# A change to a kernel

A Trainium2 kernel in raw Bass. Each change is traced through the code before it is run; then its result is given, and at the end why.

## The inputs

From the reference program:

~~~python
kernel_name = 'mk_gnn_preln_d1_gnn_r64_6adb9f'
_drawn_inputs = setup_inputs
def setup_inputs(seed: int=0):
    np.random.seed(seed)
    _w = jnp.asarray
    def _rec_inputs():
        import jax
        import jax.numpy as jnp
        _gk = jax.random.key(seed)
        x = -0.000202 + 1 * jax.random.normal(jax.random.fold_in(_gk, 1), (50000, 128), jnp.float32)
        src = jax.random.randint(jax.random.fold_in(_gk, 2), (12500,), 0, 50000, jnp.int32)
        dst = jax.random.randint(jax.random.fold_in(_gk, 3), (12500,), 0, 50000, jnp.int32)
        _o = jnp.argsort(dst, stable=True)
        src = src[_o]
        dst = dst[_o]
        return (x, src, dst)
    x, src, dst = _rec_inputs()
    def _L0_gnn_setup():
        import jax, jax.numpy as jnp
        import numpy as np
        N, E, D_IN, H, D_OUT = (50000, 25000, 128, 512, 128)
        def _gin_agg(x, edge_index):
            src, dst = (edge_index[0], edge_index[1])
            return x + jax.ops.segment_sum(x[src], dst, num_segments=N)
        key = jax.random.key(seed)
        ks = jax.random.split(key, 10)
        feature = jax.random.normal(ks[0], (N, D_IN), dtype=jnp.float32)
        edge_index = jax.random.randint(ks[1], (2, E), 0, N, dtype=jnp.int64)
        def lin(k, fan_in, fan_out):
            kw, kb = jax.random.split(k)
            bound = 1.0 / np.sqrt(fan_in)
            w = jax.random.uniform(kw, (fan_in, fan_out), jnp.float32, -bound, bound)
            b = jax.random.uniform(kb, (fan_out,), jnp.float32, -bound, bound)
            return (w, b)
        w1, b1 = lin(ks[2], D_IN, H)
        w2, b2 = lin(ks[3], H, H)
        w3, b3 = lin(ks[4], H, H)
        w4, b4 = lin(ks[5], H, D_OUT)
        return {'feature': feature, 'edge_index': edge_index, 'w1': w1, 'b1': b1, 'w2': w2, 'b2': b2, 'w3': w3, 'b3': b3, 'w4': w4, 'b4': b4}
    _L0_gnn_all = _L0_gnn_setup()
    _L0_gnn_in = {k: v for k, v in _L0_gnn_all.items() if k in ('w1', 'b1', 'w2', 'b2', 'w3', 'b3', 'w4', 'b4')}
    del _L0_gnn_all
    return {'x': x, 'src': src, 'dst': dst, 'L0_gnn_w1': _L0_gnn_in['w1'], 'L0_gnn_b1': _L0_gnn_in['b1'], 'L0_gnn_w2': _L0_gnn_in['w2'], 'L0_gnn_b2': _L0_gnn_in['b2'], 'L0_gnn_w3': _L0_gnn_in['w3'], 'L0_gnn_b3': _L0_gnn_in['b3'], 'L0_gnn_w4': _L0_gnn_in['w4'], 'L0_gnn_b4': _L0_gnn_in['b4']}
def setup_inputs(seed=0):
    import zlib
    import numpy as np
    out = dict(_drawn_inputs(seed))
    spreads = {}
    factors = {'L0_gnn_b1': 8.0, 'L0_gnn_b2': 7.789, 'L0_gnn_b3': 5.893}
    for name, (base, spread) in spreads.items():
        noise = np.random.default_rng([zlib.crc32(name.encode()), seed]).standard_normal(out[name].shape)
        drawn = base * np.exp(spread * noise) if base else spread * noise
        out[name] = jnp.asarray(drawn.astype(out[name].dtype))
    for name, factor in factors.items():
        out[name] = (out[name] * factor).astype(out[name].dtype)
    return out
~~~

## The kernel

This version passes the check below. Parts that the changes do not touch are left out, as marked.

~~~python
from contextlib import ExitStack
import concourse.bass as bass
from concourse import mybir
P = 128
ROWS = 512
SUB = ROWS // P
EPS = 1e-5
F32 = mybir.dt.float32
F32R = mybir.dt.float32r
I32 = mybir.dt.int32
ALU = mybir.AluOpType
ACT = mybir.ActivationFunctionType
def wait(engine, sem, value):
    if isinstance(value, int) and value <= 0:
        return
    engine.wait_ge(sem, value)
def gnn_kernel(nc, x, src, dst, w1, b1, w2, b2, w3, b3, w4, b4, out):
    N, D = x.shape
    E = src.shape[0]
    H = w1.shape[1]
    KC = H // P
    T = -(-N // ROWS)
    TE = -(-E // P)
    TE2 = TE + TE % 2
    TE4 = (TE + 2 + 3) // 4 * 4
    LAST_E = E - (TE - 1) * P
# ... lines 27 to 33 stand in the diff
    AHEAD = ZERO_FIRST - FIRST
    LOOP1 = LOOP0 + (ZERO_LATE - AHEAD - LOOP0) // 2 * 2
    assert D == P and H % P == 0 and SUB == KC == 4 and TE4 <= P and T >= 16 and TE4 >= 20
    assert SUM_ROWS % ROWS == 0 and E0 <= LEAD and AHEAD >= E0 + 3 + LEAD and LOOP1 <= TE2 - (E0 + 4)
    assert LOOP0 + 2 <= LOOP1 <= T - 3 and TE2 + LAG <= T + E0 + 3 and (TE2 - E0) % 2 == 0
# ... lines 39 to 44 stand in the diff
    with ctx:
        def sb(name, shape, dt=F32):
            return ctx.enter_context(nc.sbuf_tensor(name, shape, dt))
        def sem(name):
            return ctx.enter_context(nc.semaphore(name))
        w_hi = {n: sb(f"w{n}_hi", [P, s], F32R) for n, s in ((1, H), (2, KC * H), (3, KC * H), (4, KC * D))}
        w_lo = {n: sb(f"w{n}_lo", [P, s], F32R) for n, s in ((1, H), (2, KC * H), (3, KC * H), (4, KC * D))}
        NB = 3 * KC + 1
        b_nat = sb("b_nat", [NB, P])
# ... lines 54 to 64 stand in the diff
        agg_in = sb("agg_in", [P, 2, SUB * D])
        h0 = sb("h0", [P, 2, SUB * D])
# ... lines 67 to 70 left out
        ex2 = sb("ex2", [P, 2, ROWS])
        h2 = sb("h2", [P, 2, ROWS])
        h2_hi = sb("h2_hi", [P, 2, KC, ROWS], F32R)
        h2_lo = sb("h2_lo", [P, 2, KC, ROWS], F32R)
        z_out = sb("z_out", [P, 2, SUB * H])
# ... lines 76 to 78 left out
        x_res = sb("x_res", [P, 2, SUB * D])
# ... lines 80 to 83 left out
        key_all = sb("key_all", [P, TE4])
        win_all = sb("win_all", [P, TE4])
        edge_no = sb("edge_no", [P, TE4])
        src_f = sb("src_f", [P, TE4])
        src_all = sb("src_all", [P, TE4], I32)
# ... lines 89 to 94 stand in the diff
        general = sb("general", [P, 1])
        general_i = sb("general_i", [P, 1], I32)
# ... lines 97 to 101 left out
        dst_f = sb("dst_f", [P, TE4])
        from_f = sb("from_f", [P, TE4])
# ... lines 104 to 114 stand in the diff
        e_h_hi = sb("e_h_hi", [P, 2, D], F32R)
        e_h_lo = sb("e_h_lo", [P, 2, D], F32R)
        e_sum = sb("e_sum", [P, 2, D])
# ... lines 118 to 138 stand in the diff
        edges_loaded, consts_loaded = sem("edges_loaded"), sem("consts_loaded")
        w_loaded = {n: sem(f"w{n}_loaded") for n in range(1, 5)}
        biases_loaded, bias_tr, b_cols_ready = sem("biases_loaded"), sem("bias_tr"), sem("b_cols_ready")
        pool_const = sem("pool_const")
        w_split, w_low = sem("w_split"), sem("w_low")
        setup = sem("setup")
        edge_tr, rows_stored, shifted = sem("edge_tr"), sem("rows_stored"), sem("shifted")
        rep_nat_ready, rep_tr, rep_ready = sem("rep_nat_ready"), sem("rep_tr"), sem("rep_ready")
# ... lines 147 to 162 left out
        z_stored = [sem(f"z_stored{q}") for q in range(2)]
        out_stored = [sem(f"out_stored{q}") for q in range(2)]
# ... lines 165 to 171 left out
        zT_ps, r3_ready, a3_hi_ready, a3_lo_ready = sem("zT_ps"), sem("r3_ready"), sem("a3_hi_ready"), sem("a3_lo_ready")
        l4_ps, oT_ready, o_ps, out_ready = sem("l4_ps"), sem("oT_ready"), sem("o_ps"), sem("out_ready")
        waited = sem("waited")
        c_zeroed = sem("c_zeroed")
# ... lines 176 to 190 stand in the diff
        def node_rows(table, n):
            base = N - ROWS if isinstance(n, int) and n == T - 1 else n * ROWS
            return table[bass.ds(base, ROWS), :].rearrange("(p j) f -> p (j f)", j=SUB)
        def filled(n, q):
            return 8 * (n - q) + 16
# ... lines 196 to 207 left out
        def edges_all(engine, first, rest, unrolled=False):
# ... lines 209 to 231 left out
                body(o)
# ... lines 233 to 250 stand in the diff
        def each_tile(engine, body):
            body(0)
# ... lines 253 to 259 stand in the diff
                             zeros[:, None, 0:H].broadcast_to([P, SUM_ROWS // P, H])).then_inc(c_zeroed, 16)
                def key_load(o):
                    sp.wait_ge(c_idx, o + 1)
# ... lines 263 to 331 stand in the diff
                def add(o):
                    act.wait_ge(c_gathered, 16 * (o + 1))
                    act.activation(g_hi[0], g_in[0], ACT.Copy).then_inc(c_hi, 1)
                    act.wait_ge(c_ps, o + 1)
# ... lines 336 to 410 stand in the diff
            with pe.If(general_case > 0):
                def add(o):
                    pe.wait_ge(c_eq, o + 1)
                    pe.wait_ge(c_lo, o + 1)
                    pe.matmul(Y[0][:, :], e_eq[:, 0, 0, :], g_hi[0], start=True, stop=False)
# ... lines 416 to 444 stand in the diff
        @block.sync
        def _(sp):
            sp.wait_ge(pool_const, 2)
# ... lines 448 to 499 left out
            def load_res(n, q):
                wait(sp, out_stored[q], filled(n, q) - 16)
                sp.dma_start(x_res[:, q, :], node_rows(x, n)).then_inc(res_loaded[q], 16)
            def store_out(n, q):
                sp.wait_ge(out_ready, n + 1)
# ... lines 505 to 510 stand in the diff
                edge_part(sp, general_case, zero_and_load, i + E0 + 4, q)
                if exists(i - 2):
                    store_z(i - 2, q)
                if exists(i + 4) and not (isinstance(i, int) and i + 4 < 2):
                    load_x(i + 4, q)
                if exists(i - 2):
                    load_res(i - 2, q)
                if exists(i + 3):
# ... lines 519 to 526 stand in the diff
                .then_inc(pool_const, 1)
            pool.memset(nat_i[0:TE4, 1, :], 0).then_inc(pool_const, 1)
            pool.memset(zeros[:, :], 0.0).then_inc(pool_const, 1)
# ... lines 530 to 539 stand in the diff
            pool.iota(lane_col[:, :], pattern=[[0, 1]], base=TRASH, channel_multiplier=1).then_inc(pool_const, 1)
            pool.iota(lane_nat[0:TE4, :], pattern=[[1, P]], base=TRASH, channel_multiplier=0).then_inc(pool_const, 1)
            pool.iota(iota_nat[0:TE4, :], pattern=[[1, P]], base=0, channel_multiplier=P).then_inc(pool_const, 1)
            pool.iota(iota_col[:, :], pattern=[[P, TE4]], base=0, channel_multiplier=1).then_inc(pool_const, 1)
            pool.memset(half_neg[:, :], -0.5).then_inc(pool_const, 1)
            def gather(o, q):
# ... lines 546 to 584 left out
            def gather_general(o, q):
# ... lines 586 to 591 stand in the diff
                pool.tensor_tensor(rstd[:, q, :], mv[:, q, :, 1], half_neg[:, 0:SUB], ALU.pow).then_inc(root_ready, 1)
            def node_add(n, q):
                pool.wait_ge(h0_ready, n + 1)
                pool.wait_ge(agg_loaded[q], filled(n, q))
                pool.tensor_tensor(agg_in[:, q, :], agg_in[:, q, :], h0[:, q, :], ALU.add).then_inc(h1_ready, 1)
# ... lines 597 to 600 left out
            def step(i, q, edges):
                o = i + E0 + 3
                if exists(i + 2):
                    node_add(i + 2, q)
                if exists(i):
                    low_h2(i, 0, q)
                if exists(i + 3):
                    node_root(i + 3, 1 - q)
                if edges and E0 <= o - 1 < TE2:
                    scatter_zeroed(o - 1, q)
                if exists(i):
                    low_h2(i, 1, q)
                if edges and E0 <= o < TE2:
                    inverse_root(o, 1 - q)
                if exists(i):
                    low_h2(i, 2, q)
# ... lines 617 to 628 stand in the diff
                if n == 1:
                    act.dma_start(w_raw[n], table).then_inc(w_loaded[n], 16)
# ... lines 631 to 636 left out
            for at, table in ((0, b1), (KC, b2), (2 * KC, b3), (3 * KC, b4)):
                rows = table.shape[0] // P
# ... lines 639 to 641 left out
            act.dma_start(agg_table[0:ZERO_FIRST * ROWS, :].rearrange("(p r j) f -> p r (j f)", p=P, j=SUB),
                          zeros[:, None, :].broadcast_to([P, ZERO_FIRST, ROWS])).then_inc(agg_zeroed, 16)
            late = SUM_ROWS - ZERO_LATE * ROWS
            act.dma_start(agg_table[ZERO_LATE * ROWS:SUM_ROWS, :].rearrange("(p r j) f -> p r (j f)", p=P, j=SUB),
# ... lines 646 to 653 stand in the diff
                act.activation(e_h[:, q, :], e_x[:, q, :], ACT.Relu, bias=e_rstd[:, q, 1:2], scale=e_rstd[:, q, 0:1])\
# ... lines 655 to 657 left out
                act.activation(e_h_hi[:, q, :], e_h[:, q, :], ACT.Copy).then_inc(e_hi_ready, 1)
# ... lines 659 to 712 left out
            def step(i, q):
                if isinstance(i, int) and i == FIRST:
                    act.wait_ge(b_cols_ready, 1)
                o = i + E0 + 3
                for c in range(KC):
                    if c == 1 and exists(i - 3):
                        bias_4(i - 3)
                    if exists(i + 1):
                        relu_1(i + 1, c)
                        upper_1(i + 1, c, 1 - q)
                    if c == 2:
                        if exists(i + 2):
                            upper_hT(i + 2, q)
                        edge_part(act, general_case, edge_h, o, 1 - q)
                    if c == 3 and exists(i + 3):
                        norm(i + 3, 1 - q, 0)
                    if exists(i):
                        bias_2(i, c)
                    if exists(i - 2):
                        relu_3(i - 2, c)
                    if exists(i):
                        exp_2(i, c)
                    if exists(i - 2):
                        upper_3(i - 2, c)
                    if exists(i):
                        upper_2(i, c, q)
                if exists(i + 3):
                    norm(i + 3, 1 - q, 1)
                edge_part(act, general_case, edge_sum, o, 1 - q)
# ... lines 742 to 744 left out
        def _(dve):
            chain = [0]
            def link(instruction):
# ... lines 748 to 754 stand in the diff
            link(dve.tensor_copy(nat[0:TE4, 0, :], nat_i[0:TE4, 0, :]))
# ... lines 756 to 778 left out
            dve.tensor_tensor(nat[0:TE4, 3, :], nat[0:TE4, 3, :], nat[0:TE4, 5, :], ALU.add).then_inc(rep_nat_ready, 1)
            dve.wait_ge(bad_sum, 1)
            link(dve.tensor_scalar(general[:, :], X[2][:, 1:2], 1.0, None, ALU.min))
# ... lines 782 to 787 stand in the diff
                dve.scalar_tensor_tensor(nat[0:TE4, 4, :], nat[0:TE4, 5, :], general[0:TE4, 0:1], nat[0:TE4, 0, :],
                                         ALU.mult, ALU.add).then_inc(window_ready, 1)
                link(dve.tensor_copy(win_all[:, :], iota_col[:, :]))
                link(dve.tensor_tensor(win_all[:, :], win_all[:, :], key_all[:, :], ALU.subtract))
                link(dve.scalar_tensor_tensor(win_all[:, :], win_all[:, :], general[:, 0:1], key_all[:, :],
                                              ALU.mult, ALU.add))
# ... lines 794 to 801 stand in the diff
                   .then_inc(w_low, 1)
# ... lines 803 to 904 left out
            def add_res(n, q):
# ... lines 906 to 913 stand in the diff
                for c in range(KC):
                    if exists(i + 1):
                        low_1(i + 1, c, 1 - q)
                    if c == 0 and exists(i + 3):
# ... lines 918 to 923 stand in the diff
                        edge_part(dve, general_case, edge_bias, o, 1 - q)
# ... lines 925 to 937 left out
                        low_3(i - 2, c)
# ... lines 939 to 945 stand in the diff
            def product(ps, left, right, ks):
                for k in range(ks):
                    for m, (a, b) in enumerate(PARTS):
                        last = pe.matmul(ps, left(a, k), right(b, k), start=(k == 0 and m == 0),
                                         stop=(k == ks - 1 and m == 2))
# ... lines 951 to 967 stand in the diff
                wait(pe, e_sum_ready, o)
                pe.matmul(HB[:, 0:D], e_eq[:, q, 0, :], e_h_hi[:, q, :], start=True, stop=False)
                pe.matmul(HB[:, 0:D], e_eq[:, q, 0, :], e_h_lo[:, q, :], start=False, stop=True).then_inc(e_summed, 1)
# ... lines 971 to 974 left out
            general_case = edges_all(pe, nothing, edge_step)
# ... lines 976 to 1029 left out
                def part(o, q):
                    wait(pe, out_ready, n + 1)
                    edge_step(o, q)
                return part
            def step(i, q):
                if isinstance(i, int) and i == FIRST:
                    pe.wait_ge(w_low, 4)
                for c in range(KC):
                    if exists(i + 1):
                        layer1(i + 1, c, 1 - q)
                    if exists(i):
                        layer2(i, c, q)
                    if exists(i - 2):
                        transpose_z(i - 2, c, q)
                    if exists(i - 1):
                        layer3(i - 1, c, 1 - q)
                    if c == 0 and exists(i - 3):
                        layer4(i - 3, 3)
                    if c > 0 and exists(i - 2):
                        layer4(i - 2, c - 1)
                    if c == 1 and exists(i + 2):
                        transpose_in(i + 2, q)
                    if c == 2 and exists(i - 3):
                        transpose_out(i - 3, i + 3 if exists(i + 2) else T)
                    if c == 3:
                        newest = min(i, T + 2) - 3 if isinstance(i, int) else i - 3
                        edge_part(pe, general_case, edge_product(newest), i + E0 + 3, 1 - q)
# ... lines 1057 to 1074 left out
~~~

## The check

Each version is built for the chip and then run in the instruction-level simulator with its race detector on. The run must end, and the outputs must be finite and agree with the reference within bounds. A version can fail by a data race, a semaphore race, a deadlock, NaN or inf, wrong values, a read of memory that it has not written, or a refusal by the build. The simulator fills memory that was never written with NaN and refuses most reads of bytes that still belong to an earlier tile.

## Change 1, to the kernel above

~~~diff
--- before.py
+++ after.py
@@ -27,7 +27,7 @@
     TRASH = N
     SUM_ROWS = -(-(N + P) // P) * P
     E0, LAG = 4, 2
-    FIRST, LOOP0 = -4, 4
+    FIRST, LOOP0 = -4, 6
     LEAD = 4
     ZERO_FIRST = 2 * LEAD
     ZERO_LATE = SUM_ROWS // ROWS - 2
@@ -39,6 +39,8 @@
     z_table = nc.dram_tensor("z_table", [N, H], F32).ap()
     z_sums = nc.dram_tensor("z_sums", [SUM_ROWS, H], F32).ap()
     agg_table = nc.dram_tensor("agg_table", [SUM_ROWS, D], F32).ap()
+    W = H + D
+    own_table = nc.dram_tensor("own_table", [(TE2 + 1) * P, W], F32).ap()
     key_rows = nc.dram_tensor("key_rows", [TE4 * P], F32).ap()
     win_rows = nc.dram_tensor("win_rows", [TE4 * P], F32).ap()
     ctx = ExitStack()
@@ -54,11 +56,11 @@
         b_cols = sb("b_cols", [P, NB])
         b1_col, b2_col, b3_col = (b_cols[:, k * KC:(k + 1) * KC] for k in range(3))
         b4_col = b_cols[:, 3 * KC:NB]
-        b3_row = sb("b3_row", [P, H])
-        b4_row = sb("b4_row", [P, D])
+        b34_row = sb("b34_row", [P, W])
         ident = sb("ident", [P, P])
         upper = sb("upper", [P, P])
         shift_up = sb("shift_up", [P, P])
+        shift_down = sb("shift_down", [P, P])
         ones = sb("ones", [P, P])
         zeros = sb("zeros", [P, ROWS])
         x_in = sb("x_in", [P, 2, SUB * D])
@@ -89,6 +91,7 @@
         dst_all = sb("dst_all", [P, TE4], I32)
         from_all = sb("from_all", [P, TE4], I32)
         rep_all = sb("rep_all", [P, TE4], I32)
+        out_all = sb("out_all", [P, TE4], I32)
         nat = sb("nat", [P, 6, P])
         nat_i = sb("nat_i", [P, 2, P], I32)
         bad = sb("bad", [P, 4])
@@ -104,11 +107,11 @@
         trash = sb("trash", [P, 1])
         e_key = sb("e_key", [P, 2])
         e_cnt = sb("e_cnt", [P, 3])
-        e_from = [sb(f"e_from{q}", [P, 1], I32) for q in range(4)]
-        e_dst = [sb(f"e_dst{q}", [P, 1], I32) for q in range(4)]
-        e_rep = [sb(f"e_rep{q}", [P, 1], I32) for q in range(4)]
+        e_from = sb("e_from", [P, 1], I32)
+        e_rep = sb("e_rep", [P, 1], I32)
         e_row = sb("e_row", [P, 4, P])
-        e_eq = sb("e_eq", [P, 2, 3, P], F32R)
+        e_eq = sb("e_eq", [P, 4, 2, P], F32R)
+        own = sb("own", [P, 2, W])
         e_junk = sb("e_junk", [P, P])
         e_x = sb("e_x", [P, 2, D])
         e_h = sb("e_h", [P, 2, D])
@@ -118,21 +121,19 @@
         e_bn = sb("e_bn", [P, 6])
         e_mv = sb("e_mv", [P, 2, 3])
         e_rstd = sb("e_rstd", [P, 2, 2])
-        g_in = [z_out[:, 1, r * H:(r + 1) * H] for r in range(4)]
+        g_in = [z_out[:, 0, r * H:(r + 1) * H] for r in range(4)]
         g_hi = [a1_hi[:, 0, r, :] for r in range(4)]
         g_lo = [a1_lo[:, 0, r, :] for r in range(4)]
-        f_z = [z_out[:, 0, r * H:(r + 1) * H] for r in range(4)]
+        f_z = [z_out[:, 1, r * H:(r + 1) * H] for r in range(4)]
         f_x = [x_in[:, 0, r * D:(r + 1) * D] for r in range(4)]
-        f_sum = [ex2[:, q, :] for q in range(2)]
         f_pre = [h2[:, q, :] for q in range(2)]
-        f_hi = [h2_hi[:, 0, q, :] for q in range(2)]
-        f_lo = [h2_lo[:, 0, q, :] for q in range(2)]
-        f_res = [h0[:, 0, q * D:(q + 1) * D] for q in range(2)]
-        f_out = [x_res[:, 0, q * D:(q + 1) * D] for q in range(2)]
+        f_hi = [h2_hi[:, 0, r, :] for r in range(4)]
+        f_lo = [h2_lo[:, 0, r, :] for r in range(4)]
+        f_out = [x_res[:, 0, r * D:(r + 1) * D] for r in range(4)]
         c_tot = agg_in[:, 0, :]
         w_raw = {1: x_res[:, 0, :], 2: z_out[:, 0, :], 3: z_out[:, 1, :], 4: x_res[:, 1, :]}
         banks = [ctx.enter_context(nc.psum_tensor(f"bank{i}", [P, 512], F32)) for i in range(8)]
-        X, Y, HB, OB = banks[0:4], banks[4:6], banks[6], banks[7]
+        X, Y, O, HB, OB = banks[0:4], banks[4:6], banks[6:8], banks[6], banks[7]
         ZTB, Z = banks[1], banks[2:4]
         def L1B(n, c):
             return X[c] if isinstance(n, int) and n == 0 else X[0]
@@ -176,15 +177,17 @@
         c_idx, c_row, c_gathered, c_done = sem("c_idx"), sem("c_row"), sem("c_gathered"), sem("c_done")
         c_link, c_eq, c_hi, c_lo, c_ps, c_sum = (sem("c_link"), sem("c_eq"), sem("c_hi"), sem("c_lo"), sem("c_ps"),
                                                  sem("c_sum"))
-        t_idx, t_xidx, t_ridx = sem("t_idx"), sem("t_xidx"), sem("t_ridx")
+        tables_ready, own_added = sem("tables_ready"), sem("own_added")
+        own_got = [sem(f"own_got{q}") for q in range(2)]
+        own_stored = [sem(f"own_stored{q}") for q in range(2)]
         t_row = [sem(f"t_row{r}") for r in range(4)]
         t_g = [sem(f"t_g{r}") for r in range(4)]
         t_z = [sem(f"t_z{r}") for r in range(4)]
         t_x = [sem(f"t_x{r}") for r in range(4)]
-        t_stored = [sem(f"t_stored{r}") for r in range(2)]
+        t_stored = [sem(f"t_stored{r}") for r in range(4)]
         t_hi, t_lo, t_eq, t_sum_ps = sem("t_hi"), sem("t_lo"), sem("t_eq"), sem("t_sum_ps")
-        t_sum, t_pre, t_tr_ps, t_a_hi, t_a_lo = sem("t_sum"), sem("t_pre"), sem("t_tr_ps"), sem("t_a_hi"), sem("t_a_lo")
-        t_o_ps, t_res, t_out = sem("t_o_ps"), sem("t_res"), sem("t_out")
+        t_pre, t_tr_ps, t_a_hi, t_a_lo = sem("t_pre"), sem("t_tr_ps"), sem("t_a_hi"), sem("t_a_lo")
+        t_o_ps, t_out = sem("t_o_ps"), sem("t_out")
         block = ctx.enter_context(nc.Block())
         def apart(engine):
             engine.sem_inc(waited, 1)
@@ -233,18 +236,26 @@
         def o_exists(o):
             return not isinstance(o, int) or 0 <= o < TE2
         def t_exists(e):
-            return not isinstance(e, int) or 0 <= e < TE4
+            return not isinstance(e, int) or 0 <= e < TE2
         def filled4(n, r):
             return 4 * (n - r) + 16
+        T_FIRST, T_LOOP0 = -3, 12
+        T_LOOP1 = T_LOOP0 + (TE2 - 3 - T_LOOP0) // 4 * 4
+        T_END = TE2 + 9
         def quad_loop(engine, body):
-            stop = 8 + (TE4 - 14) // 4 * 4
-            for s in range(-2, 8):
+            for s in range(T_FIRST, T_LOOP0):
                 body(s, s % 4)
-            with engine.Fori(8, stop, 4) as s:
+            with engine.Fori(T_LOOP0, T_LOOP1, 4) as s:
                 for r in range(4):
                     body(s + r, r)
-            for s in range(stop, TE4 + 4):
+            for s in range(T_LOOP1, T_END):
                 body(s, s % 4)
+        def own_part(engine, general_case, part, e, q):
+            if o_exists(e):
+                with engine.If(general_case < 1):
+                    part(e, q)
+        LATE_OWN = {"gather": {0: TE2 - 2, 4: TE2 - 1}, "add": {1: TE2 - 3, 2: TE2 - 2, 6: TE2 - 1},
+                    "store": {2: TE2 - 3, 3: TE2 - 2, 7: TE2 - 1}}
         def is_general(engine):
             engine.wait_ge(setup_done, 1)
             return engine.value_load(general_i[0:1, 0:1], min_val=0, max_val=1)
@@ -253,7 +264,7 @@
             with engine.Fori(1, TE2) as o:
                 body(o)
         CHAIN_END = 16 * TE2
-        def tail_sync(sp):
+        def tail_sync(sp, own_store):
             general_case = is_general(sp)
             with sp.If(general_case > 0):
                 sp.dma_start(z_sums.rearrange("(p r) f -> p r f", p=P),
@@ -263,69 +274,78 @@
                     sp.dma_start(e_row[:, 0, :], key_rows[None, bass.ds(o * P, P)].broadcast_to([P, P]))\
                       .then_inc(c_row, 16)
                 each_tile(sp, key_load)
+                with sp.Fori(0, TE2, 2) as e:
+                    for q in range(2):
+                        own_store(e + q, q)
                 sp.wait_ge(c_done, CHAIN_END)
             sp.wait_ge(window_ready, 1)
             sp.dma_start(win_rows.rearrange("(t c) -> t c", c=P), nat[0:TE4, 4, :]).then_inc(rows_stored, 16)
             sp.wait_ge(rows_stored, 32)
             def step(s, r):
-                if t_exists(s):
-                    wait(sp, t_eq, s - 3)
-                    sp.dma_start(e_row[:, r, :], win_rows[None, bass.ds(s * P, P)].broadcast_to([P, P]))\
-                      .then_inc(t_row[r], 16)
+                if isinstance(s, int) and s in LATE_OWN["store"]:
+                    own_part(sp, general_case, own_store, LATE_OWN["store"][s], LATE_OWN["store"][s] % 2)
+                e, r2 = s + 2, (r + 2) % 4
+                if t_exists(e):
+                    wait(sp, t_eq, e - 3)
+                    sp.dma_start(e_row[:, r2, :], win_rows[None, bass.ds(e * P, P)].broadcast_to([P, P]))\
+                      .then_inc(t_row[r2], 16)
+                e = s
+                if t_exists(e):
+                    wait(sp, t_pre, e - 3)
+                    sp.wait_ge(own_stored[r % 2], filled(e, r % 2))
+                    sp.dma_start(f_z[r], own_table[bass.ds(e * P, P), 0:H]).then_inc(t_z[r], 16)
+                e, r1 = s - 5, (r + 3) % 4
+                if t_exists(e):
+                    wait(sp, t_out, e - 3)
+                    sp.dma_start(f_x[r1], own_table[bass.ds(e * P, P), H:W]).then_inc(t_x[r1], 16)
             quad_loop(sp, step)
-        def tail_pool(pool):
+        def tail_pool(pool, own_gather, general_case):
             for n in (T - 2, T - 1):
-                pool.wait_ge(out_stored[n % 2], filled(n, n % 2))
                 pool.wait_ge(z_stored[n % 2], filled(n, n % 2))
-            def step(s, r, summed):
-                r2 = (r + 2) % 4
-                if t_exists(s + 2):
-                    pool.wait_ge(t_idx, 2 * (s + 3))
-                    wait(pool, t_lo, s - 1)
-                    apart(pool)
-                    pool.indirect_dma_start(g_in[r2], None, summed,
-                                            bass.IndirectOffsetOnAxis(ap=e_from[r2][:, 0:1], axis=0))\
-                        .then_inc(t_g[r2], 16)
-                    wait(pool, t_sum, s - 1)
-                    apart(pool)
-                    pool.indirect_dma_start(f_z[r2], None, z_table,
-                                            bass.IndirectOffsetOnAxis(ap=e_dst[r2][:, 0:1], axis=0))\
-                        .then_inc(t_z[r2], 16)
-                if t_exists(s):
-                    wait(pool, t_res, s - 3)
-                    apart(pool)
-                    pool.indirect_dma_start(f_x[r], None, x,
-                                            bass.IndirectOffsetOnAxis(ap=e_dst[r][:, 0:1], axis=0))\
-                        .then_inc(t_x[r], 16)
-                e, q = s - 4, r % 2
-                if t_exists(e):
-                    pool.wait_ge(t_out, 2 * (e + 1))
-                    if not isinstance(e, int) or e > 0:
-                        pool.wait_ge(t_stored[1 - q], filled(e - 1, 1 - q))
-                    apart(pool)
-                    pool.indirect_dma_start(out, bass.IndirectOffsetOnAxis(ap=e_rep[q][:, 0:1], axis=0),
-                                            f_out[q], None, bounds_check=N - 1, oob_is_err=False)\
-                        .then_inc(t_stored[q], 16)
-            general_case = is_general(pool)
+            pool.wait_ge(zT_ps, KC * T)
+            def step(s, r, summed, rows, chained):
+                if s in LATE_OWN["gather"] and not chained:
+                    own_gather(LATE_OWN["gather"][s], LATE_OWN["gather"][s] % 2)
+                e, r3 = s + 3, (r + 3) % 4
+                if t_exists(e):
+                    wait(pool, t_lo, e - 3)
+                    pool.indirect_dma_start(g_in[r3], None, summed,
+                                            bass.IndirectOffsetOnAxis(ap=from_all[:, e:e + 1], axis=0))\
+                        .then_inc(t_g[r3], 16)
+                e, r1 = s - 9, (r + 3) % 4
+                if t_exists(e):
+                    pool.wait_ge(t_out, e + 1)
+                    if e == 0:
+                        for n in (T - 2, T - 1):
+                            pool.wait_ge(out_stored[n % 2], filled(n, n % 2))
+                    if chained and e > 0:
+                        pool.wait_ge(t_stored[(r1 + 3) % 4], filled4(e - 1, (r1 + 3) % 4))
+                    pool.indirect_dma_start(out, bass.IndirectOffsetOnAxis(ap=rows[:, e:e + 1], axis=0),
+                                            f_out[r1], None, bounds_check=N - 1, oob_is_err=False)\
+                        .then_inc(t_stored[r1], 16)
             with pool.If(general_case > 0):
                 def add(o):
                     pool.wait_ge(c_idx, o + 1)
                     apart(pool)
                     pool.indirect_dma_start(g_in[0], None, z_table,
-                                            bass.IndirectOffsetOnAxis(ap=e_from[0][:, 0:1], axis=0))\
+                                            bass.IndirectOffsetOnAxis(ap=e_from[:, 0:1], axis=0))\
                         .then_inc(c_gathered, 16)
                     pool.wait_ge(c_sum, o + 1)
                     apart(pool)
-                    pool.indirect_dma_start(z_sums, bass.IndirectOffsetOnAxis(ap=e_rep[0][:, 0:1], axis=0),
+                    pool.indirect_dma_start(z_sums, bass.IndirectOffsetOnAxis(ap=e_rep[:, 0:1], axis=0),
                                             c_tot, None, compute_op=ALU.add).then_inc(c_done, 16)
                 pool.wait_ge(c_zeroed, 16)
                 each_tile(pool, add)
+                for e in range(TE2):
+                    own_gather(e, e % 2)
                 pool.wait_ge(c_done, CHAIN_END)
-                quad_loop(pool, lambda s, r: step(s, r, z_sums))
+                for s in range(T_FIRST, T_END):
+                    step(s, s % 4, z_sums, rep_all, True)
             with pool.Else():
-                quad_loop(pool, lambda s, r: step(s, r, z_table))
-            for e in (TE4 - 2, TE4 - 1):
-                pool.wait_ge(t_stored[e % 2], filled(e, e % 2))
+                for s in range(T_FIRST, T_END):
+                    step(s, s % 4, z_table, out_all, False)
+            for e in range(TE2 - 4, TE2):
+                pool.wait_ge(t_stored[e % 4], filled4(e, e % 4))
         def tail_act(act):
             general_case = is_general(act)
             with act.If(general_case > 0):
@@ -336,75 +356,65 @@
                     act.activation(c_tot, Y[0][:, :], ACT.Copy).then_inc(c_sum, 1)
                 each_tile(act, add)
             def step(s, r):
-                if t_exists(s):
-                    act.wait_ge(t_g[r], filled4(s, r))
-                    wait(act, t_sum_ps, s - 2)
-                    act.activation(g_hi[r], g_in[r], ACT.Copy).then_inc(t_hi, 1)
-                e, q = s - 2, r % 2
+                e, r3 = s - 5, (r + 3) % 4
                 if t_exists(e):
                     act.wait_ge(t_tr_ps, e + 1)
-                    wait(act, t_o_ps, e - 1)
-                    act.activation(f_hi[q], X[q][:, :], ACT.Relu).then_inc(t_a_hi, 1)
+                    wait(act, t_o_ps, e - 3)
+                    act.activation(f_hi[r3], X[r3][:, :], ACT.Relu).then_inc(t_a_hi, 1)
+                e, r1 = s + 1, (r + 1) % 4
+                if t_exists(e):
+                    act.wait_ge(t_g[r1], filled4(e, r1))
+                    wait(act, t_sum_ps, e - 3)
+                    act.activation(g_hi[r1], g_in[r1], ACT.Copy).then_inc(t_hi, 1)
             quad_loop(act, step)
-        def tail_dve(dve):
+        def tail_dve(dve, own_add):
             general_case = is_general(dve)
             with dve.If(general_case > 0):
                 def add(o):
                     wait(dve, c_done, 16 * o)
-                    dve.tensor_copy(e_from[0][:, :], src_all[:, bass.ds(o, 1)]).then_inc(c_link, 1)
-                    dve.tensor_copy(e_key[:, 0:1], key_all[:, bass.ds(o, 1)]).then_inc(c_link, 1)
-                    dve.wait_ge(c_link, 2 * (o + 1))
-                    dve.tensor_copy(e_rep[0][:, :], rep_all[:, bass.ds(o, 1)]).then_inc(c_idx, 1)
+                    dve.tensor_copy(e_from[:, :], src_all[:, bass.ds(o, 1)]).then_inc(c_link, 1)
+                    dve.tensor_copy(e_rep[:, :], rep_all[:, bass.ds(o, 1)]).then_inc(c_idx, 1)
                     dve.wait_ge(c_row, 16 * (o + 1))
-                    dve.tensor_scalar(e_eq[:, 0, 0, :], e_row[:, 0, :], e_key[:, 0:1], None, ALU.is_equal)\
+                    dve.tensor_scalar(e_eq[:, 0, 0, :], e_row[:, 0, :], key_all[:, bass.ds(o, 1)], None, ALU.is_equal)\
                        .then_inc(c_eq, 1)
                     dve.wait_ge(c_hi, o + 1)
                     dve.tensor_tensor(g_lo[0], g_in[0], g_hi[0].bitcast(F32), ALU.subtract).then_inc(c_lo, 1)
                 each_tile(dve, add)
+                with dve.Fori(0, TE2, 2) as e:
+                    for q in range(2):
+                        own_add(e + q, q)
                 dve.wait_ge(c_done, CHAIN_END)
+            dve.wait_ge(out_stored[(T - 2) % 2], filled(T - 2, (T - 2) % 2))
             def step(s, r):
-                r2, r1, q = (r + 2) % 4, (r + 3) % 4, r % 2
-                if t_exists(s + 2):
-                    for done in (t_g, t_z, t_x):
-                        wait(dve, done[r2], filled4(s + 2, r2) - 16)
-                    dve.tensor_copy(e_from[r2][:, :], from_all[:, bass.ds(s + 2, 1)]).then_inc(t_idx, 1)
-                    dve.tensor_copy(e_dst[r2][:, :], dst_all[:, bass.ds(s + 2, 1)]).then_inc(t_idx, 1)
-                e = s - 1
-                if t_exists(e):
-                    dve.wait_ge(t_row[r1], filled4(e, r1))
-                    wait(dve, t_sum_ps, e - 1)
-                    for d in (-1, 0, 1):
-                        if t_exists(e + d):
-                            last = dve.tensor_scalar(e_eq[:, 1 - q, d + 1, :], e_row[:, r1, :],
-                                                     win_all[:, bass.ds(e + d, 1)], None, ALU.is_equal)
-                    last.then_inc(t_eq, 1)
+                if isinstance(s, int) and s in LATE_OWN["add"]:
+                    own_part(dve, general_case, own_add, LATE_OWN["add"][s], LATE_OWN["add"][s] % 2)
+                e = s - 8
+                if t_exists(e):
+                    dve.wait_ge(t_o_ps, e + 1)
+                    dve.wait_ge(t_x[r], filled4(e, r))
+                    wait(dve, t_stored[r], filled4(e, r) - 16)
+                    dve.tensor_tensor(f_out[r], O[r % 2][:, 0:D], f_x[r], ALU.add).then_inc(t_out, 1)
+                e, r2 = s - 6, (r + 2) % 4
+                if t_exists(e):
+                    dve.wait_ge(t_a_hi, e + 1)
+                    dve.scalar_tensor_tensor(f_lo[r2], X[r2][:, :], 0.0, f_hi[r2].bitcast(F32), ALU.max, ALU.subtract)\
+                       .then_inc(t_a_lo, 1)
+                e, r1 = s - 3, (r + 1) % 4
+                if t_exists(e):
+                    dve.wait_ge(t_sum_ps, e + 1)
+                    dve.wait_ge(t_z[r1], filled4(e, r1))
+                    wait(dve, t_tr_ps, e - 1)
+                    dve.tensor_tensor(f_pre[r1 % 2], Y[r1 % 2][:, :], f_z[r1], ALU.add).then_inc(t_pre, 1)
                 if t_exists(s):
                     dve.wait_ge(t_hi, s + 1)
-                    wait(dve, t_sum_ps, s - 2)
                     dve.tensor_tensor(g_lo[r], g_in[r], g_hi[r].bitcast(F32), ALU.subtract).then_inc(t_lo, 1)
-                e = s - 2
-                if t_exists(e):
-                    dve.wait_ge(t_a_hi, e + 1)
-                    wait(dve, t_o_ps, e - 1)
-                    dve.scalar_tensor_tensor(f_lo[q], X[q][:, :], 0.0, f_hi[q].bitcast(F32), ALU.max, ALU.subtract)\
-                       .then_inc(t_a_lo, 1)
-                e = s - 3
-                if t_exists(e):
-                    dve.wait_ge(t_o_ps, e + 1)
-                    dve.wait_ge(t_x[(r + 1) % 4], filled4(e, (r + 1) % 4))
-                    dve.tensor_tensor(f_res[1 - q], X[3 - q][:, 0:D], f_x[(r + 1) % 4], ALU.add).then_inc(t_res, 1)
-                    wait(dve, t_stored[1 - q], filled(e, 1 - q) - 16)
-                    dve.tensor_copy(e_rep[1 - q][:, :], rep_all[:, bass.ds(e, 1)]).then_inc(t_out, 1)
-                    dve.wait_ge(t_res, e + 1)
-                    dve.tensor_tensor(f_out[1 - q], f_res[1 - q], b4_row[:, :], ALU.add).then_inc(t_out, 1)
-                e = s - 1
-                if t_exists(e):
-                    dve.wait_ge(t_sum_ps, e + 1)
-                    dve.wait_ge(t_z[r1], filled4(e, r1))
-                    dve.tensor_tensor(f_sum[1 - q], Y[1 - q][:, :], f_z[r1], ALU.add).then_inc(t_sum, 1)
-                    dve.wait_ge(t_sum, e + 1)
-                    wait(dve, t_tr_ps, e - 1)
-                    dve.tensor_tensor(f_pre[1 - q], f_sum[1 - q], b3_row[:, :], ALU.add).then_inc(t_pre, 1)
+                    dve.wait_ge(t_row[r], filled4(s, r))
+                    wait(dve, t_sum_ps, s - 3)
+                    for d in (0, 1):
+                        if t_exists(s + d):
+                            last = dve.tensor_scalar(e_eq[:, r, d, :], e_row[:, r, :],
+                                                     win_all[:, bass.ds(s + d, 1)], None, ALU.is_equal)
+                    last.then_inc(t_eq, 1)
             quad_loop(dve, step)
         def tail_pe(pe, product):
             general_case = is_general(pe)
@@ -416,29 +426,28 @@
                     pe.matmul(Y[0][:, :], e_eq[:, 0, 0, :], g_lo[0], start=False, stop=True).then_inc(c_ps, 1)
                 each_tile(pe, add)
             def step(s, r):
-                q = r % 2
-                e = s - 2
+                e, r1 = s - 7, (r + 1) % 4
+                if t_exists(e):
+                    pe.wait_ge(t_a_lo, e + 1)
+                    wait(pe, t_out, e - 1)
+                    product(O[r1 % 2][:, 0:D], lambda a, k: (f_hi, f_lo)[a][r1][:, k * P:(k + 1) * P],
+                            lambda b, k: (w_hi, w_lo)[b][4][:, k * D:(k + 1) * D], KC).then_inc(t_o_ps, 1)
+                e = s - 4
                 if t_exists(e):
                     pe.wait_ge(t_pre, e + 1)
-                    wait(pe, t_a_lo, e - 1)
+                    wait(pe, t_a_lo, e - 3)
                     for c in range(KC):
-                        last = pe.transpose(X[q][:, c * P:(c + 1) * P], f_pre[q][:, c * P:(c + 1) * P], ident[:, :])
+                        last = pe.transpose(X[r][:, c * P:(c + 1) * P], f_pre[r % 2][:, c * P:(c + 1) * P], ident[:, :])
                     last.then_inc(t_tr_ps, 1)
-                e = s - 3
-                if t_exists(e):
-                    pe.wait_ge(t_a_lo, e + 1)
-                    wait(pe, t_res, e - 1)
-                    product(X[3 - q][:, 0:D], lambda a, k: (f_hi, f_lo)[a][1 - q][:, k * P:(k + 1) * P],
-                            lambda b, k: (w_hi, w_lo)[b][4][:, k * D:(k + 1) * D], KC).then_inc(t_o_ps, 1)
-                e = s - 1
-                if t_exists(e):
-                    pe.wait_ge(t_lo, s + 1 if t_exists(s) else TE4)
+                e, r2 = s - 2, (r + 2) % 4
+                if t_exists(e):
+                    pe.wait_ge(t_lo, e + 2 if t_exists(e + 1) else TE2)
                     pe.wait_ge(t_eq, e + 1)
-                    wait(pe, t_sum, e - 1)
-                    blocks = [d for d in (-1, 0, 1) if t_exists(e + d)]
+                    wait(pe, t_pre, e - 1)
+                    blocks = [d for d in (0, 1) if t_exists(e + d)]
                     for d in blocks:
                         for m, part in enumerate((g_hi, g_lo)):
-                            last = pe.matmul(Y[1 - q][:, :], e_eq[:, 1 - q, d + 1, :], part[(r + 3 + d) % 4],
+                            last = pe.matmul(Y[r2 % 2][:, :], e_eq[:, r2, d, :], part[(r2 + d) % 4],
                                              start=(d == blocks[0] and m == 0), stop=(d == blocks[-1] and m == 1))
                     last.then_inc(t_sum_ps, 1)
             quad_loop(pe, step)
@@ -505,6 +514,9 @@
                 if isinstance(n, int) and n == T - 1:
                     sp.wait_ge(out_stored[1 - q], filled(T - 2, 1 - q))
                 sp.dma_start(node_rows(out, n), x_res[:, q, :]).then_inc(out_stored[q], 16)
+            def own_store(e, q):
+                sp.wait_ge(own_added, e + 1)
+                sp.dma_start(own_table[bass.ds(e * P, P), :], own[:, q, :]).then_inc(own_stored[q], 16)
             def step(i, q):
                 if isinstance(i, int) and i == 2:
                     sp.wait_ge(w_low, 4)
@@ -519,8 +531,9 @@
                     load_agg(i + 3, 1 - q)
                 if exists(i - 3):
                     store_out(i - 3, 1 - q)
+                own_part(sp, general_case, own_store, i - 6, q)
             node_loop(sp, step)
-            tail_sync(sp)
+            tail_sync(sp, own_store)
         @block.gpsimd
         def _(pool):
             pool.iota(nat_i[0:TE4, 0, :], pattern=[[1, P]], base=N - (TE - 1) * P, channel_multiplier=P)\
@@ -530,10 +543,13 @@
             pool.memset(ones[:, :], 1.0).then_inc(pool_const, 1)
             pool.memset(ident[:, :], 0.0).then_inc(pool_const, 1)
             pool.memset(shift_up[:, :], 0.0).then_inc(pool_const, 1)
-            pool.wait_ge(pool_const, 6)
+            pool.memset(shift_down[:, :], 0.0).then_inc(pool_const, 1)
+            pool.wait_ge(pool_const, 7)
             pool.affine_select(out=ident[:, :], in_=ident[:, :], compare_op=ALU.not_equal, fill=1.0, base=0,
                                pattern=[[-1, P]], channel_multiplier=1).then_inc(pool_const, 1)
             pool.affine_select(out=shift_up[:, :], in_=shift_up[:, :], compare_op=ALU.not_equal, fill=1.0, base=-1,
+                               pattern=[[-1, P]], channel_multiplier=1).then_inc(pool_const, 1)
+            pool.affine_select(out=shift_down[:, :], in_=shift_down[:, :], compare_op=ALU.not_equal, fill=1.0, base=1,
                                pattern=[[-1, P]], channel_multiplier=1).then_inc(pool_const, 1)
             pool.affine_select(out=upper[:, :], in_=ones[:, :], compare_op=ALU.is_gt, fill=0.0, base=0,
                                pattern=[[1, P]], channel_multiplier=-1).then_inc(pool_const, 1)
@@ -586,6 +602,14 @@
                 if o > E0:
                     gather(o, q)
             edges_all(pool, gather_general, rest_general, unrolled=True)
+            def own_gather(e, q):
+                z_last = min(e + LEAD - 1, T - 1)
+                pool.wait_ge(z_stored[z_last % 2], filled(z_last, z_last % 2))
+                wait(pool, own_stored[q], filled(e, q) - 16)
+                for part, table in ((own[:, q, 0:H], z_table), (own[:, q, H:W], x)):
+                    pool.indirect_dma_start(part, None, table,
+                                            bass.IndirectOffsetOnAxis(ap=dst_all[:, e:e + 1], axis=0))\
+                        .then_inc(own_got[q], 16)
             def node_root(n, q):
                 pool.wait_ge(var_ready, n + 1)
                 wait(pool, nmr_ready, n - 1)
@@ -617,12 +641,16 @@
                     low_h2(i, 3, q)
                 if edges and E0 < o + 1 < TE2:
                     gather(o + 1, q)
+                if edges and i == LEAD + 1:
+                    pool.wait_ge(tables_ready, 1)
+                if edges and 0 <= i - LEAD - 1 < TE2:
+                    own_gather(i - LEAD - 1, 1 - q)
             with pool.If(general_case > 0):
                 node_loop(pool, lambda i, q: step(i, q, False))
             with pool.Else():
                 for i in range(FIRST, T + 3):
                     step(i, i % 2, True)
-            tail_pool(pool)
+            tail_pool(pool, own_gather, general_case)
         @block.scalar
         def _(act):
             def load_w(n, table):
@@ -646,8 +674,8 @@
                           zeros[:, None, :].broadcast_to([P, late // ROWS, ROWS])).then_inc(agg_zeroed, 16)
             for n, table in ((1, w1), (2, w2), (3, w3), (4, w4)):
                 load_w(n, table)
-            act.dma_start(b3_row[:, :], b3[None, :].broadcast_to([P, H])).then_inc(consts_loaded, 16)
-            act.dma_start(b4_row[:, :], b4[None, :].broadcast_to([P, D])).then_inc(consts_loaded, 16)
+            act.dma_start(b34_row[:, 0:H], b3[None, :].broadcast_to([P, H])).then_inc(consts_loaded, 16)
+            act.dma_start(b34_row[:, H:W], b4[None, :].broadcast_to([P, D])).then_inc(consts_loaded, 16)
             def edge_h(o, q):
                 act.wait_ge(e_nmr, o + 1)
                 wait(act, e_lo_ready, o - 1)
@@ -748,7 +776,7 @@
                 chain[0] += 1
                 instruction.then_inc(setup, 1)
                 dve.wait_ge(setup, chain[0])
-            dve.wait_ge(pool_const, 14)
+            dve.wait_ge(pool_const, 16)
             link(dve.tensor_copy(nat[0:TE4, 5, :], lane_nat[0:TE4, :]))
             link(dve.tensor_copy(trash[:, :], lane_col[:, :]))
             dve.wait_ge(edges_loaded, 64)
@@ -782,6 +810,14 @@
             dve.tensor_copy(general_i[:, :], general[:, :]).then_inc(setup_done, 1)
             dve.wait_ge(rep_tr, 1)
             dve.tensor_copy(rep_all[:, :], Y[0][:, 0:TE4]).then_inc(rep_ready, 1)
+            dve.wait_ge(edge_tr, 4)
+            link(dve.tensor_tensor(nat[0:TE4, 2, 0:1], nat[0:TE4, 0, 0:1], X[2][0:TE4, 2:3], ALU.is_gt))
+            link(dve.tensor_tensor(nat[0:1, 2, 0:1], nat[0:1, 0, 0:1], nat[0:1, 0, 0:1], ALU.is_equal))
+            link(dve.tensor_tensor(nat[0:TE4, 2, 1:2], nat[0:TE4, 0, 0:1], nat[0:TE4, 5, 0:1], ALU.subtract))
+            link(dve.tensor_tensor(nat[0:TE4, 2, 1:2], nat[0:TE4, 2, 1:2], nat[0:TE4, 2, 0:1], ALU.mult))
+            dve.tensor_tensor(nat[0:TE4, 3, 0:1], nat[0:TE4, 2, 1:2], nat[0:TE4, 5, 0:1], ALU.add).then_inc(rep_nat_ready, 1)
+            dve.wait_ge(rep_tr, 2)
+            link(dve.tensor_copy(out_all[:, :], Y[1][:, 0:TE4]))
             def window_tables():
                 link(dve.tensor_copy(nat[0:TE4, 5, :], iota_nat[0:TE4, :]))
                 link(dve.tensor_tensor(nat[0:TE4, 5, :], nat[0:TE4, 5, :], nat[0:TE4, 0, :], ALU.subtract))
@@ -794,8 +830,8 @@
                 link(dve.scalar_tensor_tensor(dst_f[:, :], key_all[:, :], float(N), key_all[:, :], ALU.is_lt, ALU.mult))
                 link(dve.tensor_copy(dst_all[:, :], dst_f[:, :]))
                 link(dve.tensor_tensor(from_f[:, :], dst_f[:, :], src_f[:, :], ALU.subtract))
-                link(dve.scalar_tensor_tensor(from_all[:, :], from_f[:, :], general[:, 0:1], src_f[:, :],
-                                              ALU.mult, ALU.add))
+                dve.scalar_tensor_tensor(from_all[:, :], from_f[:, :], general[:, 0:1], src_f[:, :],
+                                         ALU.mult, ALU.add).then_inc(tables_ready, 1)
             def low_w(n):
                 dve.wait_ge(w_split, n)
                 dve.tensor_tensor(w_lo[n][:, :], w_raw[n], w_hi[n][:, :].bitcast(F32), ALU.subtract)\
@@ -906,8 +942,11 @@
                 dve.wait_ge(o_ps, n + 1)
                 dve.wait_ge(res_loaded[q], filled(n, q))
                 dve.tensor_tensor(x_res[:, q, :], x_res[:, q, :], HB[:, :], ALU.add).then_inc(out_ready, 1)
+            def own_add(e, q):
+                dve.wait_ge(own_got[q], 2 * filled(e, q))
+                dve.tensor_tensor(own[:, q, :], own[:, q, :], b34_row[:, :], ALU.add).then_inc(own_added, 1)
             def step(i, q):
-                if isinstance(i, int) and i == LOOP0 - 1:
+                if isinstance(i, int) and i == 1:
                     dve.wait_ge(consts_loaded, 32)
                     window_tables()
                 o = i + E0 + 3
@@ -918,6 +957,7 @@
                         norm(i + 3, 1 - q)
                     if c == 1:
                         edge_part(dve, general_case, edge_stats, o, 1 - q)
+                        own_part(dve, general_case, own_add, i - 6, q)
                         if exists(i + 3):
                             norm_bias(i + 3, 1 - q)
                     if c == 2:
@@ -939,7 +979,7 @@
                     if exists(i - 1):
                         copy_z(i - 1, c, 1 - q)
             node_loop(dve, step)
-            tail_dve(dve)
+            tail_dve(dve, own_add)
         @block.tensor
         def _(pe):
             PARTS = ((0, 0), (0, 1), (1, 0))
@@ -951,17 +991,21 @@
                 return last
             W = {n: (w_hi[n], w_lo[n]) for n in range(1, 5)}
             HT, A1, H2, A3 = (hT_hi, hT_lo), (a1_hi, a1_lo), (h2_hi, h2_lo), (a3_hi, a3_lo)
-            pe.wait_ge(pool_const, 8)
+            pe.wait_ge(pool_const, 10)
             pe.wait_ge(setup, 4)
             pe.transpose(X[1][:, 0:TE4], nat[0:TE4, 1, :], ident[0:TE4, 0:TE4]).then_inc(edge_tr, 1)
             pe.transpose(X[0][:, 0:TE4], nat[0:TE4, 0, :], ident[0:TE4, 0:TE4]).then_inc(edge_tr, 1)
             pe.matmul(X[2][0:TE4, 0:1], shift_up[0:TE4, 0:TE4], nat[0:TE4, 0, 0:1], start=True, stop=True)\
+              .then_inc(edge_tr, 1)
+            pe.matmul(X[2][0:TE4, 2:3], shift_down[0:TE4, 0:TE4], nat[0:TE4, 0, P - 1:P], start=True, stop=True)\
               .then_inc(edge_tr, 1)
             pe.wait_ge(bad_ready, 1)
             pe.matmul(X[2][:, 1:2], ones[0:TE4 - 2, :], bad[0:TE4 - 2, 0:1], start=True, stop=False)
             pe.matmul(X[2][:, 1:2], ones[:, :], bad[:, 1:2], start=False, stop=True).then_inc(bad_sum, 1)
             pe.wait_ge(rep_nat_ready, 1)
             pe.transpose(Y[0][:, 0:TE4], nat[0:TE4, 3, :], ident[0:TE4, 0:TE4]).then_inc(rep_tr, 1)
+            pe.wait_ge(rep_nat_ready, 2)
+            pe.transpose(Y[1][:, 0:TE4], nat[0:TE4, 3, :], ident[0:TE4, 0:TE4]).then_inc(rep_tr, 1)
             def edge_step(o, q):
                 pe.wait_ge(e_lo_ready, o + 1)
                 pe.wait_ge(e_compared, o + 1)
~~~

### Trace

1. Hunks in order.
- `LOOP0` 4 to 6. `own_table` is added in DRAM.
- `b34_row` merges the two bias rows. `shift_down`, `out_all` and `own` are new. `e_eq` becomes [P,4,2,P], and `e_from`/`e_rep` become single.
- `g_in` moves to `z_out[:,0]`, `f_z` to `z_out[:,1]`. `f_hi`, `f_lo` and `f_out` get four slots. `O` names banks 6 and 7.
- Semaphores: `tables_ready`, `own_added`, `own_got`, `own_stored` and four `t_stored` come in. `t_idx`, `t_sum` and `t_res` go.
- The tails of all five engines are rewritten. `own_gather`, `own_add` and `own_store` enter the node loop.
- Setup gains a `shift_down` matmul into `X[2]` column 2 and a second transpose into `Y[1]`. `window_tables` runs at i=1.

2. Constants: T=98, TE=TE2=98, TE4=100, SUM_ROWS=50176, ZERO_LATE=96, AHEAD=12, so LOOP1=6+78=84. The assertions hold: 84<=90, 8<=84<=95, 100<=105. Tail: T_LOOP1=12+83//4*4=92, T_END=107. Symbolic s runs 12..91, so s-9>=3 and s+2<=93, all inside 0..97.

3. `pool_const`: seven increments precede `wait_ge(pool_const, 7)`, then ident 8, shift_up 9, shift_down 10, upper 11, and four iotas and `half_neg` reach 16. DVE waits 16 and PE waits 10. Both match.

4. `shift_down`: 1+p-j=0 at j=p+1, so output row m takes row m-1, column 127: the previous tile's last key. Lane 0 becomes key if larger, else TRASH. Row 0 is forced to 1 by `is_equal` with itself. `nat[...,5,0]` is N from `lane_nat`. The overwrite of `nat[...,3,0:1]` follows `rep_tr` 1, and `Y[1]` is read after `rep_tr` 2. A key that starts in tile e is now written by e only, and blocks 0 and 1 collect its edges if no key reaches a third tile. With 12500 edges over 50000 nodes none does. The lane rule inside a tile is in left-out lines.

5. Does the new matmul collide in bank X[2]? It follows the `shift_up` matmul with no wait, and DVE reads column 0 in a left-out line, presumably after the third `edge_tr`. The Trainium skill (PSUM) says two engines on one bank and quadrant collide even at different columns. The bytes differ, and `first_mm` clears only bits, so column 0 survives. The column 2 read itself waits `edge_tr` 4 and follows `bad_sum`. The wait before the column 0 read is not printed, so this remains an open risk.

6. Own pipeline, first trips. Pool i=5: `tables_ready` (DVE i=1), then `own_gather(0, 0)` waits `z_stored[1]`>=filled(3,1)=32. SP issues z3 at i=5, before the later parts of that step. Two DMAs give `own_got[0]`=32, and DVE i=6 waits 2*16. SP i=6 stores when `own_added`>=1. Pool i=7, e=2, waits `own_stored[0]`>=16, from SP i=6. No cycle.

7. Is parity enough for z? Gather 0 waits z3 (and z1), not z2's own count. The first 128 sorted dst reach about row 512, in tiles 0 and 1. The reuse wait for z0's buffer is left out; z2's rows are not read. Gather 1 waits z4, so z2 too; later gathers accumulate both parities. The lead of 4 tiles covers the sorted-position deviation of about half a tile.

8. `f_z` is loaded by SP into `z_out[:,1]` with no `z_stored` wait. Is z97's store still reading it? SP i=100 ran `own_store(94)`, which needs `own_added`>=95. That needs gather 94, and the pool issued it only after waiting z_last=min(97,97)'s store. So that chain orders it. PE's read of z97 precedes `out_ready` 98, which SP also waited for. For `g_in` the pool waits both `z_stored` and `zT_ps`.

9. Late tiles: pool s=0 gathers 96 after store 94 (SP i=100). DVE adds 95 at s=1, 96 at s=2. SP stores 95 at s=2, 96 at s=3. Pool s=4 gathers 97 after store 95. DVE adds 97 at s=6, and SP stores it at s=7. Each needs only earlier steps of the others.

10. Tail at s=20. ACT writes `g_hi` for 21 after `t_sum_ps`>=18, so sum 17 and the older readers of that slot are done. DVE `g_lo` 20 waits `t_hi` 21, which carries ACT's wait. `e_eq` slot 0 waits `t_sum_ps` 17, so sum 16 is done. PE sums 18 with `t_lo`>=20, `t_eq`>=19 and `t_pre`>=17; Y[0] was read for 16. PE transposes 16 after `t_a_lo`>=13, so X[0] is free of 12. PE product 13 uses slot 1 and O[1] after `t_out`>=12, so 11 was read. DVE add 12 reads O[0] and waits `t_x[0]`, `t_stored[0]`>=filled4(12,0)-16=48, which covers 8.

11. Cycle check at step s: DVE needs PE s-1, ACT s-1, SP s-2 (row) and Pool s-3. PE s needs DVE s-1. ACT s needs pool s-2 and PE s-1 (for the transpose). Pool s needs DVE s-1. SP s needs t_eq of s-2, t_pre of s-4 and t_out of s-9. All point backwards. At the end, e=97 uses block 0 alone and `t_lo`>=TE2.

12. First tail reuse: `e_row` is overwritten by SP after `out_ready` 98, when DVE edge work is past. `x_res[:,0]` waits `out_stored[0]` for 96. Banks 6 and 7 are first written at s=7 and s=8, after DVE and ACT entered the tail. `f_x` reads `own_table` for an e whose `own_stored` SP had already waited for.

13. Output: pool waits `out_stored` for 96 and 97 before its first scatter. Unique rows make unchained scatters disjoint; TRASH rows exceed N-1 and are dropped. Biases: `f_z` carries b3, `f_x` carries b4. The final four `t_stored` waits cover 94..97.

14. Space: growth is about 7 KiB (own 5120, e_eq 1024, shift_down 512, out_all 400). The total cannot be formed, since several tensors are left out. Removal of `apart` in the tail's steps drops calls of `engine.sem_inc(waited, 1)`.

15. No printed line shows a certain fault. The riskiest new access is the `f_z` load over `z_out[:,1]`, closed by `own_store(94)` through `z_stored`. The remaining risks are the X[2] neighbour write of step 5 and the unseen space total. The forecast is a pass.

Verdict before the run: it passes the check (chance of passing: 71 in 100).

### Result

The version failed with a data race.

~~~text
PsumBankConflict: PSUM bank conflict (core 0): DVE READ(bank2) and the earlier PE WRITE(bank2) both use PSUM bank 2, partitions 0-31, and nothing orders them: the earlier instruction is PE instruction #4 and engine DVE is only synchronized with PE instructions through #3.
Prior Instruction I-14592 :  PE Matmult out=[dt.float32@bank2_set+2:[[512, 100], [1, 1]]] in=[dt.float32@nat_set+127:[[768, 100], [1, 1]], dt.float32@shift_down_set:[[128, 100], [1, 100]]] start_tensor_calc=True stop_tensor_calc=True tile_size=(128, 128) tile_position=(0, 0)  update:S[edge_tr]++1
Current Instruction I-11214 : DVE TensorTensor wait:S[edge_tr]>=3 out=[dt.float32@nat_set+639:[[768, 98], [1, 1]]] in=[dt.float32@nat_set+127:[[768, 98], [1, 1]], dt.float32@bank2_set:[[512, 98], [1, 1]]] op=AluOpType.is_gt  update:S[setup]++1
~~~

## Trying a fix

Step 5 found this: PE's `shift_down` matmul (I-14592) writes bank2 column 2 while DVE's I-11214, waiting only `edge_tr`>=3, reads column 0. The new write must follow that read; `wait_ge(bad_ready, 1)`, already guarding the next bank2 write, supplies the order.

~~~diff
--- before.py
+++ after.py
@@ -998,7 +998,7 @@
             pe.matmul(X[2][0:TE4, 0:1], shift_up[0:TE4, 0:TE4], nat[0:TE4, 0, 0:1], start=True, stop=True)\
               .then_inc(edge_tr, 1)
+            pe.wait_ge(bad_ready, 1)
             pe.matmul(X[2][0:TE4, 2:3], shift_down[0:TE4, 0:TE4], nat[0:TE4, 0, P - 1:P], start=True, stop=True)\
               .then_inc(edge_tr, 1)
-            pe.wait_ge(bad_ready, 1)
             pe.matmul(X[2][:, 1:2], ones[0:TE4 - 2, :], bad[0:TE4 - 2, 0:1], start=True, stop=False)
             pe.matmul(X[2][:, 1:2], ones[:, :], bad[:, 1:2], start=False, stop=True).then_inc(bad_sum, 1)
~~~

The write now stands behind the wait that already separated the `bad` matmuls from the column 0 read. DVE's wait for `bad_sum` covers its next read of the bank, and `edge_tr` 4 is awaited only after that, so no cycle arises. The `bad` group's start leaves column 2's data alone. Counts and space are unchanged. The main risk is a second fault in the rewritten tails or in a left-out user of `Y[1]`. Chance of passing: 77 in 100.

The patched version passed the check.

The run confirms that the moved matmul ends the reported conflict and that no second fault stops the check; the patched version was not run on a chip. The patch cures the fault. It gives up only the freedom of the `shift_down` matmul to run before `bad_ready`. That `bad_ready` follows the column 0 read rests on left-out lines, and the run agrees. Moving the output, and the DVE operand that reads it, to `Y[1]` might be another mend; no earlier printed setup line writes that bank, but left-out lines may, and it was not tried.

## Why change 1 failed

The deciding rule is the one that step 5 cites from the Trainium skill's page on PSUM: bank and 32-partition quadrant count, not columns. Before the change, `shift_up` was the last PE write to bank 2 ahead of `pe.wait_ge(bad_ready, 1)`, so the third `edge_tr` covered all that PE had issued there. A chip can be harmed: the page measured TensorE writes against VectorE reads raising `PSUM_COLLISION` when they overlap, with the readers mostly getting some wrong data.

The trace in hindsight. Step 5 found the pair and the right rule, then left it as an open risk: "The bytes differ" and "`first_mm` clears only bits" answer a question about values, while the rule is about bank and quadrant. The unprinted wait did not have to be seen. Before the change the printed setup raised `edge_tr` three times, and a line that the change leaves alone could hardly wait for a fourth. Between the two matmuls PE waits for nothing, and its next wait, `bad_ready`, came after the new one. Step 15 called this a remaining risk yet forecast a pass.

Steps 6 and 8 fit the printed code: own tile 0 has its gather at i=5 and its add at i=6, and `min(97, 97)` makes gather 94 wait for the store of z97. The items listed in step 14 sum to 7056 bytes before the removed and merged buffers, a rough figure only. Step 13 calls the output rows unique, though the lane rule inside a tile is not printed; the patched version passed with those lines unchanged.

To carry over. When a matmul is added into a PSUM bank that another engine reads or writes, compare bank and 32-partition quadrant, not columns. Where both match, require the other engine's access to wait for the new matmul or the new matmul to wait for that access.
